# Reworking the end of the projection phase: staging places for V, order of the sync-engine loads, position of the ones memset, and moving the last two third-part subtractions from VectorE to GpSimd

A Trainium2 kernel in raw Bass, reviewed for correctness before it was run.

## The reference

~~~python
import numpy as np
import jax
import jax.numpy as jnp
def _softmax(x, axis=-1):
    return jax.nn.softmax(x, axis=axis)
def _gelu(x):
    return jax.nn.gelu(x, approximate=True)
def _silu(x):
    return jax.nn.silu(x)
def _sigmoid(x):
    return jax.nn.sigmoid(x)
def _layernorm(x, axis=-1, eps=1e-05):
    m = jnp.mean(x, axis=axis, keepdims=True)
    v = jnp.var(x, axis=axis, keepdims=True)
    return (x - m) / jnp.sqrt(v + eps)
def _scatter_add(tgt, idx, src, axis=0):
    return tgt.at[idx].add(src)
def _segment_sum(src, seg, n):
    return jax.ops.segment_sum(src, seg, n)
kernel_name = 'mk_seq_postln_d1_jaxref_r4_0ec9a3'
def setup_inputs(seed: int=0):
    np.random.seed(seed)
    _w = jnp.asarray
    def _L0_attn_setup():
        import jax, jax.numpy as jnp
        import numpy as np
        NUM_HEADS = 32
        MAX_BIAS_LENGTH = 256
        ROPE_BASE = 10000.0
        def _rope_cos_sin(seq_len, head_dim, dtype):
            half = head_dim // 2
            inv_freq = 1.0 / ROPE_BASE ** (jnp.arange(0, half, dtype=jnp.float32) / half)
            t = jnp.arange(seq_len, dtype=jnp.float32)
            freqs = jnp.outer(t, inv_freq)
            return (jnp.cos(freqs).astype(dtype), jnp.sin(freqs).astype(dtype))
        def _apply_rope(x, cos, sin):
            half = x.shape[-1] // 2
            x1, x2 = (x[..., :half], x[..., half:])
            c = cos[None, :, None, :]
            s = sin[None, :, None, :]
            return jnp.concatenate([x1 * c - x2 * s, x1 * s + x2 * c], axis=-1)
        key = jax.random.key(seed)
        ks = jax.random.split(key, 7)
        B, S, Dm = (2, 512, 512)
        std = 1.0 / np.sqrt(Dm)
        return {'hidden_states': jax.random.normal(ks[0], (B, S, Dm), jnp.float32), 'Wq': jax.random.normal(ks[1], (Dm, Dm), jnp.float32) * std, 'Wk': jax.random.normal(ks[2], (Dm, Dm), jnp.float32) * std, 'Wv': jax.random.normal(ks[3], (Dm, Dm), jnp.float32) * std, 'Wo': jax.random.normal(ks[4], (Dm, Dm), jnp.float32) * std, 'learnable_bias': jax.random.normal(ks[5], (NUM_HEADS, MAX_BIAS_LENGTH), jnp.float32) * 0.001, 'softmax_offset': jnp.zeros((NUM_HEADS,), jnp.float32)}
    _L0_attn_in = _L0_attn_setup()
    def _L0_ffn_setup():
        import jax, jax.numpy as jnp
        import numpy as np
        BLOCK = 32
        FP4_MAX = 6.0
        FP4_EMAX = 2.0
        def _quant_dequant_mxfp4(x):
            shape = x.shape
            xb = x.reshape(*shape[:-1], shape[-1] // BLOCK, BLOCK)
            amax = jnp.max(jnp.abs(xb), axis=-1, keepdims=True)
            exp = jnp.floor(jnp.log2(jnp.maximum(amax, jnp.finfo(x.dtype).tiny))) - FP4_EMAX
            scale = jnp.where(amax > 0, jnp.exp2(exp), jnp.ones_like(amax))
            q = jnp.clip(xb / scale, -FP4_MAX, FP4_MAX)
            aq = jnp.abs(q)
            lsb = jnp.where(aq < 2.0, 0.5, jnp.where(aq < 4.0, 1.0, 2.0))
            qr = jnp.round(q / lsb) * lsb
            return (qr * scale).reshape(shape)
        key = jax.random.key(seed)
        k1, k2, k3 = jax.random.split(key, 3)
        B, S, K, N = (4, 512, 512, 512)
        inp = jax.random.normal(k1, (B, S, K), dtype=jnp.float32)
        weight = jax.random.normal(k2, (N, K), dtype=jnp.float32) * (1.0 / np.sqrt(K))
        bias = jax.random.normal(k3, (N,), dtype=jnp.float32) * 0.02
        return {'input': inp, 'weight': weight, 'bias': bias}
    _L0_ffn_in = _L0_ffn_setup()
    _d = {'L0_attn_hidden_states': _L0_attn_in['hidden_states'], 'L0_attn_Wq': _L0_attn_in['Wq'], 'L0_attn_Wk': _L0_attn_in['Wk'], 'L0_attn_Wv': _L0_attn_in['Wv'], 'L0_attn_Wo': _L0_attn_in['Wo'], 'L0_attn_learnable_bias': _L0_attn_in['learnable_bias'], 'L0_attn_softmax_offset': _L0_attn_in['softmax_offset'], 'L0_ffn_weight': _L0_ffn_in['weight'], 'L0_ffn_bias': _L0_ffn_in['bias']}
    _x0 = _d['L0_attn_hidden_states']
    _d['L0_attn_hidden_states'] = jax.random.normal(jax.random.fold_in(jax.random.key(seed), 1), (4, 1024, 512), dtype=_x0.dtype)
    del _x0
    return _d
def reference(L0_attn_hidden_states, L0_attn_Wq, L0_attn_Wk, L0_attn_Wv, L0_attn_Wo, L0_attn_learnable_bias, L0_attn_softmax_offset, L0_ffn_weight, L0_ffn_bias):
    def _L0_attn_ref(hidden_states, Wq, Wk, Wv, Wo, learnable_bias, softmax_offset):
        import jax, jax.numpy as jnp
        import numpy as np
        NUM_HEADS = 32
        MAX_BIAS_LENGTH = 256
        ROPE_BASE = 10000.0
        def _rope_cos_sin(seq_len, head_dim, dtype):
            half = head_dim // 2
            inv_freq = 1.0 / ROPE_BASE ** (jnp.arange(0, half, dtype=jnp.float32) / half)
            t = jnp.arange(seq_len, dtype=jnp.float32)
            freqs = jnp.outer(t, inv_freq)
            return (jnp.cos(freqs).astype(dtype), jnp.sin(freqs).astype(dtype))
        def _apply_rope(x, cos, sin):
            half = x.shape[-1] // 2
            x1, x2 = (x[..., :half], x[..., half:])
            c = cos[None, :, None, :]
            s = sin[None, :, None, :]
            return jnp.concatenate([x1 * c - x2 * s, x1 * s + x2 * c], axis=-1)
        B, S, Dm = hidden_states.shape
        H = NUM_HEADS
        D = Dm // H
        scale = D ** (-0.5)
        q = (hidden_states @ Wq.T).reshape(B, S, H, D)
        k = (hidden_states @ Wk.T).reshape(B, S, H, D)
        v = (hidden_states @ Wv.T).reshape(B, S, H, D)
        cos, sin = _rope_cos_sin(S, D, q.dtype)
        q = _apply_rope(q, cos, sin)
        k = _apply_rope(k, cos, sin)
        q = q.transpose(0, 2, 1, 3)
        k = k.transpose(0, 2, 1, 3)
        v = v.transpose(0, 2, 1, 3)
        scores = jnp.einsum('bhid,bhjd->bhij', q, k) * scale
        i = jnp.arange(S)[:, None]
        j = jnp.arange(S)[None, :]
        diag = i - j
        causal = diag >= 0
        in_band = causal & (diag < MAX_BIAS_LENGTH)
        bias = jnp.where(in_band, learnable_bias[:, jnp.clip(diag, 0, MAX_BIAS_LENGTH - 1)], 0.0)
        scores = scores + bias[None]
        scores = jnp.where(causal[None, None], scores, -jnp.inf)
        off = softmax_offset[None, :, None]
        m = jnp.maximum(jnp.max(scores, axis=-1), off)
        p = jnp.exp(scores - m[..., None])
        denom = jnp.sum(p, axis=-1) + jnp.exp(off - m)
        out = jnp.einsum('bhij,bhjd->bhid', p, v) / denom[..., None]
        out = out.transpose(0, 2, 1, 3).reshape(B, S, Dm)
        return out @ Wo.T
    def _L0_ffn_ref(input, weight, bias):
        import jax, jax.numpy as jnp
        import numpy as np
        BLOCK = 32
        FP4_MAX = 6.0
        FP4_EMAX = 2.0
        def _quant_dequant_mxfp4(x):
            shape = x.shape
            xb = x.reshape(*shape[:-1], shape[-1] // BLOCK, BLOCK)
            amax = jnp.max(jnp.abs(xb), axis=-1, keepdims=True)
            exp = jnp.floor(jnp.log2(jnp.maximum(amax, jnp.finfo(x.dtype).tiny))) - FP4_EMAX
            scale = jnp.where(amax > 0, jnp.exp2(exp), jnp.ones_like(amax))
            q = jnp.clip(xb / scale, -FP4_MAX, FP4_MAX)
            aq = jnp.abs(q)
            lsb = jnp.where(aq < 2.0, 0.5, jnp.where(aq < 4.0, 1.0, 2.0))
            qr = jnp.round(q / lsb) * lsb
            return (qr * scale).reshape(shape)
        orig_shape = input.shape
        a = _quant_dequant_mxfp4(input.reshape(-1, orig_shape[-1]))
        w = _quant_dequant_mxfp4(weight)
        out = jnp.einsum('mk,nk->mn', a, w) + bias
        return out.reshape(*orig_shape[:-1], weight.shape[0])
    x = L0_attn_hidden_states
    x = _layernorm(x + _L0_attn_ref(x, L0_attn_Wq, L0_attn_Wk, L0_attn_Wv, L0_attn_Wo, L0_attn_learnable_bias, L0_attn_softmax_offset), axis=-1)
    x = _layernorm(x + _L0_ffn_ref(x, L0_ffn_weight, L0_ffn_bias), axis=-1)
    return x
_drawn_inputs = setup_inputs
def setup_inputs(seed=0):
    import zlib
    import numpy as np
    out = dict(_drawn_inputs(seed))
    spreads = {'L0_attn_softmax_offset': (0.0, 2.0)}
    factors = {'L0_attn_learnable_bias': 175.54, 'L0_ffn_bias': 4.037}
    for name, (base, spread) in spreads.items():
        noise = np.random.default_rng([zlib.crc32(name.encode()), seed]).standard_normal(out[name].shape)
        drawn = base * np.exp(spread * noise) if base else spread * noise
        out[name] = jnp.asarray(drawn.astype(out[name].dtype))
    for name, factor in factors.items():
        out[name] = (out[name] * factor).astype(out[name].dtype)
    return out
~~~

## The kernel before

This version passed the check below.

Parts that the change does not touch are left out, as marked.

~~~python
from contextlib import ExitStack
import numpy as np
import concourse.bass as bass
from concourse import mybir
FP32 = mybir.dt.float32
FP32R = mybir.dt.float32r
BF16 = mybir.dt.bfloat16
I32 = mybir.dt.int32
ALU = mybir.AluOpType
ACT = mybir.ActivationFunctionType
AX = mybir.AxisListType
P = 128
B, S, DM = 4, 1024, 512
H, D = 32, 16
HALF = D // 2
SCALE = 0.25
assert SCALE == D ** -0.5
BIAS = 256
HG = 4
G = H // HG
TOK = B * S
NK = DM // P
CH = 512
NCH = S // CH
NB = S // P
BAND = 3 * P
EXT = 512
PARTS = 3
STACK = 6 * D
ROWS = STACK + PARTS
VW = 2 * D
VS = D + 1
NEG = -1.0e30
LOWEST = -3.0e38
EPS = 1.0e-5
QBLK = 32
TINY = 2.0 ** -124
Q_PART = (0, 0, 0, 1, 1, 2)
K_DMAS = ((0, 3), (3, 2), (5, 1))
TILES = [(c, J) for c in range(NCH) for J in range(4 * (c + 1))]
NT = len(TILES)
NU = 2 * NT
T_OF_CHUNK = (4, NT)
# ... lines 44 to 51 left out
BANDED = [T for T in range(NT) if band_cols(T)[1]]
NBAND = len(BANDED)
# ... lines 54 to 63 left out
MAX_UNITS = max_units()
NMU = len(MAX_UNITS)
NM = HG * NMU
AHEAD = 2
SPREAD = 22
# ... lines 69 to 71 left out
PV_LEFT, EVAC_LEFT, OT_LEFT = 1, 1, 4
EVAC_0, OT_0, MT_LEFT = 9, 13, 1
W_UNITS = (6, 8, 10, 12)
RING = 3
PBANKS = 5
PAIRS = B * 8
BESIDE_0 = 12
PLACES = 6
FIRST_ORDER = [(0, k) for k in range(NM)] + [(1, k) for k in range(4)] + [(0, "M")] + [(1, k) for k in range(4, NM)]
FIRST_USES = {use: i for i, use in enumerate(FIRST_ORDER)}
FIRST_STEPS = len(FIRST_ORDER)
SEAM = 3
def beside(pair, place):
    slot = (pair - BESIDE_0) * PLACES + place
    slots = (PAIRS - BESIDE_0) * PLACES
    found = [m for m in range(2 * NM) if m * slots // (2 * NM) == slot] if slot >= 0 else []
    assert len(found) < 2
    return found[0] if found else None
def part_turn(pair):
    def buf(pair):
        return pair % 4 if pair < PAIRS - 8 else 1 + 2 * (pair % 2)
    return buf(pair), sum(buf(x) == buf(pair) for x in range(pair))
def v_turn(pair):
    def slot(pair):
        return pair % 2 if pair < PAIRS - 8 else 1
    return slot(pair), sum(slot(x) == slot(pair) for x in range(pair))
def parts_uses(pair):
    return [sum(part_turn(x)[0] == i for x in range(pair)) for i in range(4)]
def v_uses(pair):
    return [sum(v_turn(x)[0] == i for x in range(pair)) for i in range(2)]
def ring_order(first, last):
    order = []
    for b in range(B):
        more = not (last and b >= B - AHEAD)
        for u in range(NU):
            if more:
                order += [(b, k) for ks in units_beside(u) for k in ks]
            if u == MT_LEFT and not (last and b > B - AHEAD):
                order.append((b - 1, "M"))
            if not (first and b == 0) and u == OT_LEFT:
                order.append((b - 1, "O1"))
            if u == OT_0:
                order.append((b, "O0"))
            if last and b == B - 1 and u in W_UNITS:
                order.append((b, f"W{W_UNITS.index(u)}"))
        if last and b == B - 1:
            order.append((b, "O1"))
    return {use: i for i, use in enumerate(order)}
FIRST_GROUP, MIDDLE, LAST_GROUP = range(3)
RING_ORDER = (ring_order(True, False), ring_order(False, False), ring_order(False, True))
PER_GROUP = len(RING_ORDER[MIDDLE])
assert PER_GROUP % RING == 0
BEFORE_1 = FIRST_STEPS + len(RING_ORDER[FIRST_GROUP]) - PER_GROUP
ALL_USES = BEFORE_1 + (G - 1) * PER_GROUP + len(RING_ORDER[LAST_GROUP])
# ... lines 126 to 141 left out
FIRST = 8
# ... lines 143 to 146 left out
LEAD = 5
# ... lines 148 to 154 left out
def build(nc, hT, h, wqT, wkT, wvT, woT, bias, bias_rev, offset, wff, bff, cos, sin, out):
    ctx = ExitStack()
    with ctx:
        def sb(name, shape, dt=FP32):
            return ctx.enter_context(nc.sbuf_tensor(name, shape, dt))
        def sem(name):
            return ctx.enter_context(nc.semaphore(name))
        def dram(name, shape, dt):
            return nc.dram_tensor(name, shape, dt).ap()
# ... lines 164 to 168 left out
        with nc.sbuf_tensor("split", [P, 2, NK * 4, DM], FP32R) as split:
# ... lines 170 to 179 left out
        with nc.sbuf_tensor("rope_tables", [P, 3, CH], FP32) as rope_tables:
# ... lines 181 to 196 left out
        shift_parts = sb("shift_parts", [HG * NB, PARTS, P], BF16)
        shift_rest = sb("shift_rest", [HG * NB, P])
        hT_in3 = sb("hT_in3", [P, CH])
        den = sb("den", [P, 2, 4, HG])
# ... lines 201 to 206 left out
        hT_in = [stack[:, 3, :, :].rearrange("p a t -> p (a t)").bitcast(FP32)[:, 3 * CH:4 * CH]
                 for stack in (q_stack, k_stack)] + [work[:, 3, :], hT_in3[:, :]]
        rope_cos = [rope_tables[:, 0, :], rope_tables[:, 1, :]]
        rope_sin = [o_sb[:, 0, :], o_sb[:, 1, :]]
        arena = probs[:, :, :, :].rearrange("p a b t -> p (a b) t")
        rot = [(arena[:, 0:2, :], arena[:, 8:10, :])[x % 2] for x in range(PAIRS - 2)] + \
            [attn[:, 0:2, :], attn[:, 16:18, :]]
        raw = [(arena[:, 2:4, :], arena[:, 4:6, :], arena[:, 6:8, :])[x % 3] for x in range(PAIRS - 2)] + \
            [attn[:, 2:4, :], attn[:, 18:20, :]]
        rest = arena[:, 10:12, :]
        part_bufs = [stack[:, i, :, :].rearrange("p a t -> p (a t)")[:, 0:PARTS * 2 * CH]
                     .rearrange("p (s a t) -> p s a t", s=PARTS, a=2)
                     for stack in (q_stack, k_stack) for i in (2, 3)]
        v_kept = v_sb[:, :, :, :].rearrange("p r j w -> p r (j w)")[:, :, 0:NB * HG * VS]
        v_in = v_kept.rearrange("p r (j w) -> p r j w", j=NB)
        v_out = v_kept.rearrange("p r (h w) -> p r h w", w=VS)
        ps = ctx.enter_context(nc.psum_tensor("ps", [P, 8, CH], FP32))
        ps_ring = ps[:, 0:RING, :]
        ps_s = ps[:, 3:7, :].rearrange("p (r a) t -> p r a t", r=2)
        ps_o = ps[:, 7, :]
        st3 = [q_stack[:, i, :, :].rearrange("p a t -> p (a t)").bitcast(FP32) for i in range(4)] + \
              [k_stack[:, i, :, :].rearrange("p a t -> p (a t)").bitcast(FP32) for i in range(4)]
        def wide(i, half):
            return st3[i][:, half * W3 * DM:(half + 1) * W3 * DM].rearrange("p (w n) -> p w n", w=W3)
        wo_sb = st3[0].rearrange("p (k n) -> p k n", k=NK)
# ... lines 232 to 235 left out
        x2 = [wide(6, 0), wide(6, 1), wide(7, 0), wide(7, 1)]
        res = [probs[:, 0, 0:2, :], probs[:, 0, 2:4, :]]
        qs = [probs[:, 1, 0:2, :], probs[:, 1, 2:4, :]]
        rounded = probs[:, 2, 0:2, :]
        zv = probs[:, 2, 2:4, :]
        total, mant = work[:, 0:2, :], work[:, 2:4, :]
        aq = [v_sb[:, i].rearrange("p j w -> p (j w)").bitcast(BF16)[:, 0:W3 * DM]
              .rearrange("p (w n) -> p w n", w=W3) for i in range(2)]
        aq_T = [v_sb[:, i].rearrange("p j w -> p (j w)").bitcast(BF16)[:, W3 * DM:2 * W3 * DM]
                .rearrange("p (w n) -> p w n", w=W3) for i in range(2)]
        w_q, w_mant = wide(4, 0), wide(4, 1)
# ... lines 247 to 254 left out
        NQ = DM // QBLK
# ... lines 256 to 357 left out
        def _(sp):
# ... lines 359 to 362 left out
            def load_hT(chunk, kt):
                sp.dma_start(hT_in[kt], hT.rearrange("(k p) t -> p k t", p=P)[:, kt, chunk * CH:(chunk + 1) * CH])\
                    .then_inc(hT_loaded[kt], 16)
            def load_rope(c, r):
                for table, src in ((rope_cos, cos), (rope_sin, sin)):
                    sp.dma_start(table[r], src[:, r, c * CH:(c + 1) * CH]).then_inc(rope_loaded[r], 16)
# ... lines 369 to 373 left out
            load_rope(0, 0)
            load_rope(0, 1)
            sp.wait_ge(w_lo[0], NK)
            sp.dma_start(w_in[2], wkT.rearrange("(k p) n -> p k n", p=P)).then_inc(w_loaded[NK + 1], 16)
# ... lines 378 to 383 left out
            sp.dma_start(ext_q_dram, ext_q).then_inc(ext_stored, 16)
            def load_stack(g, b, buf):
                def rows(scr, s0, ns):
                    return scr[s0:s0 + ns, :, bass.ds(g * HG, HG), b * S:(b + 1) * S]\
                        .rearrange("s d h t -> (s d) h t")
                for r, s in enumerate(Q_PART):
                    sp.dma_start(q_stack[D * r:D * (r + 1), buf, :, :], rows(q_parts, s, 1))\
                        .then_inc(stack_loaded[buf], 16)
                for r, ns in K_DMAS:
                    sp.dma_start(k_stack[D * r:D * (r + ns), buf, :, :], rows(k_parts, 0, ns))\
                        .then_inc(stack_loaded[buf], 16)
            def load_v(g, b, buf):
                sp.dma_start(v_in[:, buf, :, :],
                             v_dram[b * S:(b + 1) * S, bass.ds(g * HG * VS, HG * VS)]
                             .rearrange("(j p) w -> p j w", p=P)).then_inc(v_loaded[buf], 16)
            def skewed(vectors, head, heads):
                return bass.AP(tensor=vectors.tensor, offset=head * EXT,
                               ap=[[1, P], [EXT, heads], [1, BAND]])
            def load_bias_q(g, hl):
                sp.dma_start(bias_q[:, hl:hl + 1, :], skewed(ext_q_dram, g * HG + hl, 1))\
                    .then_inc(bias_q_loaded[hl], 16)
            def load_bias_k(g):
                sp.dma_start(bias_in, skewed(ext_k_dram, g * HG, HG)).then_inc(bias_in_loaded, 16)
            def load_shift(n, buf):
                wait_then_address(shift_split, n + 1)
                for s in range(PARTS):
                    sp.dma_start(q_stack[STACK + s:STACK + s + 1, buf, :, :]
                                 .rearrange("p h (i t) -> p (h i) t", t=P),
                                 shift_parts[:, s, :]).then_inc(shift_loaded[buf], 16)
            def store_parts(done):
                b, c, q = done // 8, done // 4 % 2, done % 4
                dst = (q_parts, k_parts)[q // 2]
                buf = part_turn(done)[0]
                wait_then_address(rot_lo, done + 1)
                for s in range(PARTS):
                    for a in range(2):
                        row = a * HALF + (q % 2) * 4
                        sp.dma_start(
                            dst[s, row:row + 4, :, b * S + c * CH:b * S + (c + 1) * CH]
                            .rearrange("d h t -> (d h) t"),
                            part_bufs[buf][:, s, a, :]).then_inc(parts_stored[buf], 16)
            def wait_parts(pairs):
                for i in range(4):
                    sp.wait_ge(parts_stored[i], FIRST + 96 * parts_uses(pairs)[i])
            def loads_beside(b, q):
                if (b, q) == (1, 1):
                    sp.wait_ge(ones_set, 1)
                    sp.wait_ge(w_lo[1], NK)
                    wait_parts(8)
                    load_stack(0, 0, 0)
                    sp.wait_ge(ext_stored, 16 * 2)
                    for hl in range(HG):
                        load_bias_q(0, hl)
                    load_bias_k(0)
                if (b, q) == (2, 2):
                    wait_parts(16)
                    load_stack(0, 1, 1)
                if (b, q) == (3, 2):
                    wait_parts(24)
                    load_stack(0, 2, 2)
                if (b, q) == (3, 4):
                    sp.wait_ge(v_stored[0], FIRST + 16 * v_uses(24)[0])
                    sp.wait_ge(v_stored[1], FIRST + 16 * v_uses(8)[1])
                    load_v(0, 0, 0)
                if (b, q) == (3, 1):
                    load_shift(0, 0)
            for b in range(B):
                for pair in range(8):
                    c, q = pair // 4, pair % 4
                    slot = v_turn(8 * b + pair)[0]
                    wait_then_address(v_ready, FIRST + b * 8 + pair + 1)
                    sp.dma_start(
                        v_dram[b * S + c * CH + q * P:b * S + c * CH + (q + 1) * P, :]
                        .rearrange("p (h w) -> p h w", w=VS), v_out[:, slot]).then_inc(v_stored[slot], 16)
                    chunk, done = 2 * b + c, 8 * b + pair
                    if q == 1 and chunk < 2 * B - 1:
                        sp.wait_ge(hT_lo, NK * (chunk + 1))
                        for kt in range(NK):
                            load_hT(chunk + 1, kt)
                    if q == 3 and chunk < 2 * B - 1 or q == 0 and chunk:
                        sp.wait_ge(raw_read_dve, FIRST + done)
                        sp.wait_ge(sin_ready, FIRST + done)
                        load_rope((c + 1) % 2 if q == 3 else c, (done - 1) % 2)
                    if b or pair:
                        store_parts(8 * b + pair - 1)
                    loads_beside(b, pair)
            store_parts(PAIRS - 1)
            wait_parts(PAIRS)
            for i in range(2):
                sp.wait_ge(v_stored[i], FIRST + 16 * v_uses(PAIRS)[i])
            load_shift(1, 1)
            def phase2(g, kind):
                last = kind == LAST_GROUP
                for b in range(B):
                    n = g * B + b
                    more = not (last and b >= B - AHEAD)
                    wait_then_address(scored, FIRST + n * NU)
                    if not (last and b >= 1):
                        gs, bs = ahead(g, b, 3)
                        load_stack(gs, bs, bs)
                    if last and b == 2:
                        sp.dma_start(wff_sb, wff.rearrange("(k p) n -> p k n", p=P)).then_inc(wff_loaded, 16)
                        sp.dma_start(bff_in, bff.partition_broadcast(PARTS)).then_inc(bff_loaded, 16)
# ... lines 487 to 494 left out
                    if b == 1 and not last:
                        for hl in range(HG):
                            wait_then_address(ring_read, Use(g, b, (hl + 1) * NMU - 1, kind).before + 1)
                            load_bias_q(g + 1, hl)
                    if more:
# ... lines 500 to 521 left out
        def _(pe):
# ... lines 523 to 526 left out
            def maxima(g, b, ks, use_of):
                for k in ks:
# ... lines 529 to 534 left out
                    pe.matmul(ps_ring[:, use.bank, 0:c1 - c0], q_stack[0:STACK, b, hl, I * P:(I + 1) * P],
                              k_stack[0:STACK, b, hl, c0:c1], start=True, stop=True).then_inc(ring_filled, 1)
            def scores(g, b, n, u, between):
                c, J, i0, w = tile_cols(u // 2)
                if u == 0:
                    if isinstance(n, int) and n == 3:
                        pe.wait_ge(ones_set, 5)
                    pe.wait_ge(shift_loaded[b], 16 * PARTS * (g + 1))
                    pe.wait_ge(bias_split, 3 * (g + 1))
# ... lines 544 to 548 left out
                for hh in range(2):
                    hl = 2 * (u % 2) + hh
                    mm = pe.matmul(ps_s[:, u % 2, hh, 0:w], k_stack[0:ROWS, b, hl, J * P:(J + 1) * P],
                                   q_stack[0:ROWS, b, hl, i0:i0 + w], start=not in_bank,
                                   stop=bool(in_bank or not bw), skip_group_check=bool(in_bank))
                    if bw and not in_bank:
                        for s in range(2):
                            rhs = bias_r[g % 2][:, s, hl, b0:b0 + bw]
                            mm = pe.matmul(ps_s[:, u % 2, hh, 0:bw], ident_r[:, :], rhs,
                                           start=False, stop=(s == 1))
# ... lines 559 to 561 left out
            def pv(g, b, n, T):
                c, J, i0, w = tile_cols(T)
                pe.wait_ge(exp_done, FIRST + n * NU + 2 * T + 2)
                if T == 0:
                    pe.wait_ge(v_loaded[b % 2], 16 * (g * 2 + b // 2 + 1))
                if J == 0:
                    pe.wait_ge(o_copied, FIRST + n * 2 + c)
                for hl in range(HG):
                    mm = pe.matmul(ps_o[VW * hl:VW * hl + VS, i0 - CH * c:CH],
                                   v_in[:, b % 2, J, VS * hl:VS * (hl + 1)], probs[:, T % 3, hl, 0:w],
                                   start=(J == 0), stop=(T + 1 in T_OF_CHUNK))
                mm.then_inc(pv_done, 1)
            def transpose_out(n, c, use):
                pe.wait_ge(o_copied, FIRST + n * 2 + c + 1)
                wait_use(use)
                for i in range(4):
                    mm = pe.transpose(ps_ring[:, use.bank, i * P:(i + 1) * P],
                                      o_sb[:, c, i * P:(i + 1) * P], ident[:, :])
                mm.then_inc(ring_filled, 1)
            def transpose_shift(n, use):
                pe.wait_ge(shift_steps, 4 * n + 2)
                wait_use(use)
                pe.transpose(ps_ring[0:HG * NB, use.bank, 0:P], shift[:, :], ident[:, :]).then_inc(ring_filled, 1)
            def transpose_weight(kt, use):
                pe.wait_ge(wq_steps, 24)
# ... lines 587 to 614 left out
            def begin(tile):
                if tile >= PBANKS:
# ... lines 617 to 619 left out
                    else:
                        pe.wait_ge(raw_ready, FIRST + old // 3 + 1)
                        pe.wait_ge(raw_read_dve, FIRST + old // 3 + 1)
            for chunk in range(2 * B):
                for kt in range(NK):
# ... lines 625 to 664 left out
            pe.wait_ge(v_ready, FIRST + 32)
            pe.wait_ge(raw_read_dve, FIRST + 32)
            pe.wait_ge(ones_set, 4)
            def phase2(g, kind):
                last = kind == LAST_GROUP
# ... lines 670 to 749 left out
        def _(act):
            start_counters(act, [raw_ready, v_ready, exp_done, o_copied, at_evac, a_evac, out_ready])
            def take_up(n):
# ... lines 753 to 755 left out
                if n >= 3:
                    act.wait_ge(rot_ready, FIRST + 2 * (n - 2))
                if bank < 7:
                    act.activation(raw[n], ps[:, bank:bank + 2, :], ACT.Copy).then_inc(raw_ready, 1)
                else:
                    act.activation(raw[n][:, 0, :], ps[:, 7, :], ACT.Copy)
                    act.activation(raw[n][:, 1, :], ps[:, RING, :], ACT.Copy).then_inc(raw_ready, 1)
            def take_values(n):
                act.wait_ge(proj_done, 3 * n + 3)
                slot, turn = v_turn(n)
                act.wait_ge(v_stored[slot], FIRST + 16 * turn)
                act.activation(v_out[:, slot, :, 0:D],
                               ps[:, RING + (3 * n + 2) % PBANKS, :].rearrange("p (h d) -> p h d", d=D), ACT.Copy)\
                    .then_inc(v_ready, 1)
            def first_part(n):
                buf, turn = part_turn(n)
                act.wait_ge(rot_ready, FIRST + 2 * n + 2)
                act.wait_ge(parts_stored[buf], FIRST + 96 * turn)
                act.activation(part_bufs[buf][:, 0, :, :], rot[n], ACT.Copy).then_inc(rot_hi, 1)
            def second_part(n):
                act.wait_ge(rest_ready, n + 1)
                act.activation(part_bufs[part_turn(n)[0]][:, 1, :, :], rest, ACT.Copy).then_inc(rot_mid, 1)
            act.wait_ge(ones_set, 3)
            def weight_hi(w, kt):
                if w == 0:
                    act.wait_ge(w_loaded[kt], 16)
                elif kt == 0:
                    act.wait_ge(w_loaded[NK if w == 2 else NK + 1], 16)
                act.activation(w_r[:, 0, w, kt, :], w_in[{0: 0, 2: 1, 1: 2}[w]][:, kt, :], ACT.Copy,
                               scale=1.0 if w else SCALE).then_inc(w_hi[w], 1)
            def operand_hi(chunk, kt):
                act.wait_ge(hT_loaded[kt], 16 * (chunk + 1))
                if chunk and kt < NK - 1:
                    act.wait_ge(hT_left, (NK - 1) * (chunk - 1) + kt + 1)
                elif chunk:
                    act.wait_ge(proj_done, 12 * chunk)
                act.activation(hT_r[:, 0, kt, :], hT_in[kt], ACT.Copy).then_inc(hT_hi, 1)
            for kt in range(NK):
                weight_hi(0, kt)
                operand_hi(0, kt)
            for w in (2, 1):
                for kt in range(NK):
                    weight_hi(w, kt)
            for done in range(PAIRS):
                more = done // 4 + 1 < 2 * B
                if done % 4 == 3 and more:
                    operand_hi(done // 4 + 1, 3)
                take_up(done)
                if done:
                    second_part(done - 1)
                take_values(done)
                if done % 4 == 2 and more:
                    operand_hi(done // 4 + 1, 0)
                if done < PAIRS - 1:
                    first_part(done)
                if done % 4 == 2 and more:
                    operand_hi(done // 4 + 1, 1)
                    operand_hi(done // 4 + 1, 2)
            def exp_unit(g, b, n, u):
# ... lines 815 to 817 left out
                if n == 0 and u == 4:
                    act.wait_ge(rot_lo, 32)
                pr = u % 2
                act.activation(probs[:, (u // 2) % 3, 2 * pr:2 * pr + 2, 0:w], ps_s[:, pr, :, 0:w],
# ... lines 822 to 846 left out
            act.wait_ge(zero_set, 1)
            act.wait_ge(raw_read_dve, FIRST + 32)
            seed(0, 0)
            def phase2(g, kind):
                last = kind == LAST_GROUP
                for b in range(B):
                    n = g * B + b
                    for u in range(NU):
                        exp_unit(g, b, n, u)
                        if n == 0 and u == 0:
                            first_part(PAIRS - 1)
                        if n == 0 and u == 2:
                            second_part(PAIRS - 1)
                        if n == 0 and u == 4:
                            for k in range(AHEAD):
                                exp_off(k, k)
                        seed_after(g, n, u, (g,) if b < B - 1 else () if last else (g + 1,))
                        if (b or kind != FIRST_GROUP) and u == EVAC_LEFT:
                            copy_out(n - 1, 1, NT)
                        if u == EVAC_0:
                            copy_out(n, 0, T_OF_CHUNK[0])
                    if not (last and b >= B - AHEAD):
                        exp_off(n + 2, (b + 2) % B)
                    if last and b == B - 1:
                        copy_out(n, 1, NT)
            groups(act, phase2)
            def copy_attn_T(s, par):
# ... lines 874 to 913 left out
        def _(pool):
            start_counters(pool, [sin_ready, a_ready])
            pool.memset(ext_k[:, 0:P], 0.0).then_inc(ext_zeroed, 1)
            pool.memset(ext_k[:, P + BIAS:EXT], NEG).then_inc(ext_zeroed, 1)
            pool.memset(ext_q[:, 0:P - 1], NEG).then_inc(ext_zeroed, 1)
            pool.memset(ext_q[:, P - 1 + BIAS:EXT], 0.0).then_inc(ext_zeroed, 1)
            pool.memset(ident[:, :], 0.0).then_inc(ident_set, 1)
            pool.wait_ge(ident_set, 1)
            pool.affine_select(out=ident[:, :], in_=ident[:, :], compare_op=ALU.not_equal, fill=1.0,
                               base=0, pattern=[[-1, P]], channel_multiplier=1).then_inc(ident_ready, 1)
            pool.wait_ge(ident_ready, 1)
            pool.tensor_copy(ident16[:, :], ident[:, :]).then_inc(ident_ready, 1)
            pool.wait_ge(ident_ready, 2)
            pool.memset(k_stack[STACK:ROWS, 0:2, :, :], 1.0).then_inc(ones_set, 1)
            pool.wait_ge(ones_set, 1)
            for r in range(2):
                pool.memset(v_out[:, r, :, D:VS], 1.0).then_inc(ones_set, 1)
            pool.memset(mx[:, :, :, :, :], LOWEST).then_inc(ident_ready, 1)
            pool.memset(eps[:, :], EPS).then_inc(ident_ready, 1)
            pool.memset(zero[:, :], 0.0).then_inc(zero_set, 1)
            pool.tensor_copy(ident_r[:, :], ident[:, :]).then_inc(ident_ready, 1)
            def turn_by_sine(b, pair):
                c, q = pair // 4, pair % 4
                turned = raw[b * 8 + pair]
                pool.wait_ge(raw_ready, FIRST + b * 8 + pair + 1)
                pool.wait_ge(rope_loaded[q % 2], 32 * (2 * b + c + 1))
                pool.tensor_tensor(turned, turned, rope_sin[q % 2].unsqueeze(1).broadcast_to([P, 2, CH]),
                                   ALU.mult).then_inc(sin_ready, 1)
            def operand_lo(chunk, kt):
                pool.wait_ge(hT_hi, NK * chunk + kt + 1)
                pool.tensor_tensor(hT_r[:, 1, kt, :], hT_in[kt], hT_r[:, 0, kt, :].bitcast(FP32),
                                   ALU.subtract).then_inc(hT_lo, 1)
            def take_bias(g, par):
                pool.wait_ge(bias_in_loaded, 16 * (g + 1))
                hi, lo = bias_r[par][:, 0, :, :], bias_r[par][:, 1, :, :]
                pool.tensor_copy(hi, bias_in[:, 0:2, ::-1]).then_inc(bias_split, 1)
                pool.wait_ge(bias_split, 3 * g + 1)
                pool.tensor_tensor(lo, bias_in[:, 0:2, ::-1], hi.bitcast(FP32), ALU.subtract)\
                    .then_inc(bias_split, 1)
                pool.tensor_copy(bias_s[:, par, :, :], bias_in[:, 2:HG, ::-1])\
                    .then_inc(bias_split, 1)
            for kt in range(NK):
                operand_lo(0, kt)
            for b in range(B):
                for pair in range(8):
                    turn_by_sine(b, pair)
                    chunk = 2 * b + pair // 4 + 1
                    if pair % 4 == 2 and chunk < 2 * B:
                        for kt in range(NK):
                            operand_lo(chunk, kt)
                    if pair == 0 and b >= 2:
                        pool.wait_ge(sin_ready, FIRST + 8 * b + 1)
                    if (b, pair) == (2, 0):
                        take_bias(0, 0)
                        pool.wait_ge(bias_split, 3)
                    if (b, pair) == (3, 0):
                        for i in (0, 2):
                            pool.wait_ge(parts_stored[i], FIRST + 96 * parts_uses(24)[i])
                        pool.memset(k_stack[STACK:ROWS, 2, :, :], 1.0).then_inc(ones_set, 1)
                        pool.wait_ge(ones_set, 4)
            pool.wait_ge(sin_ready, FIRST + 32)
            pool.wait_ge(rot_lo, 32)
            pool.wait_ge(parts_stored[3], FIRST + 96 * parts_uses(PAIRS)[3])
            pool.memset(k_stack[STACK:ROWS, 3, :, :], 1.0).then_inc(ones_set, 1)
            pool.wait_ge(ones_set, 5)
            for g in range(1, G):
                take_bias(g, g % 2)
            pool.wait_ge(ring_read, Use(G - 1, 1, NM - 1, LAST_GROUP).before + 1)
            pool.memset(ones_bf, 1.0).then_inc(ones_bf_set, 1)
            pool.wait_ge(ring_read, ALL_USES)
# ... lines 984 to 1009 left out
        def _(dve):
            start_counters(dve, [raw_read_dve, rot_ready, y_read, z_read])
            for w in (0, 2, 1):
                for kt in range(NK):
                    dve.wait_ge(w_hi[w], kt + 1)
                    dve.scalar_tensor_tensor(w_r[:, 1, w, kt, :], w_in[{0: 0, 2: 1, 1: 2}[w]][:, kt, :],
                                             1.0 if w else SCALE, w_r[:, 0, w, kt, :].bitcast(FP32),
                                             ALU.mult, ALU.subtract).then_inc(w_lo[w], 1)
            def max_unit(g, k, par, use):
                I, c0, c1 = MAX_UNITS[k % NMU]
# ... lines 1020 to 1024 left out
                if k % NMU == 0:
                    dve.wait_ge(bias_q_loaded[hl], 16 * (g + 1))
                ins = None
                if far > 0:
# ... lines 1029 to 1054 left out
            def split_shifts(n, use):
# ... lines 1056 to 1058 left out
                dve.wait_ge(shift_steps, 4 * n + 3)
                dve.tensor_tensor(shift_rest[:, :], src, shift_parts[:, 0, :], ALU.subtract).then_inc(ring_read, 1)
                dve.wait_ge(ring_read, use.before + 1)
                dve.tensor_copy(shift_parts[:, 1, :], shift_rest[:, :]).then_inc(shift_steps, 1)
                dve.wait_ge(shift_steps, 4 * n + 4)
                dve.tensor_tensor(shift_parts[:, 2, :], shift_rest[:, :], shift_parts[:, 1, :],
                                  ALU.subtract).then_inc(shift_split, 1)
            def normalise(g, b, n, c, use):
                f = n * 2 + c
# ... lines 1068 to 1077 left out
                dve.tensor_tensor(dst.rearrange("p i (h d) -> p i h d", h=HG), o[:, :, :, 0:D],
                                  rden[:, c].unsqueeze(3).broadcast_to([P, 4, HG, D]),
                                  ALU.mult).then_inc(ring_read, 1)
            def third_part(pair):
                buf = part_turn(pair)[0]
                dve.wait_ge(rot_mid, pair + 1)
                dve.tensor_tensor(part_bufs[buf][:, 2, :, :], rest, part_bufs[buf][:, 1, :, :],
                                  ALU.subtract).then_inc(rot_lo, 1)
                dve.wait_ge(rot_lo, pair + 1)
            def by_cosine(n):
                bank = RING + 3 * n % PBANKS
# ... lines 1089 to 1093 left out
                if bank < 7:
                    dve.tensor_tensor(rot[n], ps[:, bank:bank + 2, :],
                                      cosines.unsqueeze(1).broadcast_to([P, 2, CH]), ALU.mult)\
                        .then_inc(raw_read_dve, 1)
                else:
                    dve.tensor_tensor(rot[n][:, 0, :], ps[:, 7, :], cosines, ALU.mult)
                    dve.tensor_tensor(rot[n][:, 1, :], ps[:, RING, :], cosines, ALU.mult).then_inc(raw_read_dve, 1)
            def rotate(n):
                dve.wait_ge(raw_read_dve, FIRST + n + 1)
                dve.wait_ge(sin_ready, FIRST + n + 1)
                for a, op in ((0, ALU.subtract), (1, ALU.add)):
                    dve.tensor_tensor(rot[n][:, a, :], rot[n][:, a, :], raw[n][:, 1 - a, :],
                                      op).then_inc(rot_ready, 1)
            def take_rest(n):
                dve.wait_ge(rot_ready, FIRST + 2 * n + 2)
                dve.wait_ge(rot_hi, n + 1)
                dve.tensor_tensor(rest, rot[n], part_bufs[part_turn(n)[0]][:, 0, :, :],
                                  ALU.subtract).then_inc(rest_ready, 1)
            def maximum(pair, place):
                m = beside(pair, place) if pair < PAIRS else None
# ... lines 1114 to 1123 left out
            for n in range(PAIRS):
                if n == BESIDE_0 - 1:
                    dve.wait_ge(off_loaded, 16)
                    dve.tensor_scalar(neg_off[:, :], off[:, :], -1.0, None, ALU.mult).then_inc(neg_off_ready, 1)
                    dve.wait_ge(neg_off_ready, 1)
                    dve.wait_ge(ident_ready, 4)
                last = n == PAIRS - 1
                by_cosine(n)
                maximum(n, 4)
                maximum(n, 5)
                maximum(n + 1, 0)
                rotate(n)
                maximum(n + 1, 1)
                if n:
                    third_part(n - 1)
                if last:
                    dve.wait_ge(v_ready, FIRST + 32)
                    seam(0)
                maximum(n + 1, 2)
                take_rest(n)
                maximum(n + 1, 3)
            for k in range(1, SEAM):
                seam(k)
            third_part(PAIRS - 1)
            dve.wait_ge(sin_ready, FIRST + 32)
            MASK = 0x7F800000
            ROUND = 1.5 * 2.0 ** 22
            def by_block(t):
                return t.rearrange("p w (q e) -> p (w q) e", e=QBLK)
            def per_block(t, par):
                return t[:, par * W3 * NQ:(par + 1) * W3 * NQ]
            def spread(t, par):
                return per_block(t, par).unsqueeze(2).broadcast_to([P, W3 * NQ, QBLK])
# ... lines 1157 to 1201 left out
            def bias_parts():
# ... lines 1203 to 1210 left out
                own(0, bff_part).then_inc(bff_steps, 1)
                dve.tensor_tensor(bff_rest, bff_in, bff_part, ALU.subtract).then_inc(bff_steps, 1)
                dve.wait_ge(bff_steps, 3)
                dve.tensor_copy(bff_part, bff_rest).then_inc(bff_steps, 1)
                dve.wait_ge(bff_steps, 4)
                own(1, bff_part).then_inc(bff_steps, 1)
                dve.tensor_tensor(bff_in, bff_rest, bff_part, ALU.subtract).then_inc(bff_steps, 1)
                dve.wait_ge(bff_steps, 6)
                own(2, bff_in).then_inc(bff_steps, 1)
# ... lines 1220 to 1338 left out
def kernel(**inputs):
# ... lines 1340 to 1355 left out
    args = {k: nc.dram_tensor(k, list(v.shape), FP32, kind="ExternalInput").ap() for k, v in arrays.items()}
    out = nc.dram_tensor("out", [TOK, DM], FP32, kind="ExternalOutput").ap()
# ... lines 1358 to 1361 left out
~~~

## The change

The change shortens the hand-over from the projection phase to the attention phase. V gets three places in `v_sb`, so stores alternate between two of them to the end and the first V load has a place of its own. Rope tables and stacks are requested earlier, and the long memset of the ones rows moves behind the first operand splits. GpSimd takes over the third bf16 part of pairs 30 and 31, so VectorE goes straight on to the attention maxima.

~~~diff
--- before.py
+++ after.py
@@ -91,11 +91,9 @@
     def buf(pair):
         return pair % 4 if pair < PAIRS - 8 else 1 + 2 * (pair % 2)
     return buf(pair), sum(buf(x) == buf(pair) for x in range(pair))
 def v_turn(pair):
-    def slot(pair):
-        return pair % 2 if pair < PAIRS - 8 else 1
-    return slot(pair), sum(slot(x) == slot(pair) for x in range(pair))
+    return pair % 2, pair // 2
 def parts_uses(pair):
     return [sum(part_turn(x)[0] == i for x in range(pair)) for i in range(4)]
 def v_uses(pair):
     return [sum(v_turn(x)[0] == i for x in range(pair)) for i in range(2)]
@@ -216,11 +214,12 @@
         rest = arena[:, 10:12, :]
         part_bufs = [stack[:, i, :, :].rearrange("p a t -> p (a t)")[:, 0:PARTS * 2 * CH]
                      .rearrange("p (s a t) -> p s a t", s=PARTS, a=2)
                      for stack in (q_stack, k_stack) for i in (2, 3)]
-        v_kept = v_sb[:, :, :, :].rearrange("p r j w -> p r (j w)")[:, :, 0:NB * HG * VS]
-        v_in = v_kept.rearrange("p r (j w) -> p r j w", j=NB)
-        v_out = v_kept.rearrange("p r (h w) -> p r h w", w=VS)
+        v_flat = v_sb[:, :, :, :].rearrange("p r j w -> p (r j w)")
+        v_places = [v_flat[:, i * NB * HG * VS:(i + 1) * NB * HG * VS] for i in range(3)]
+        v_in = [v_places[i].rearrange("p (j w) -> p j w", j=NB) for i in (0, 2)]
+        v_out = [v_places[i].rearrange("p (h w) -> p h w", w=VS) for i in (1, 2)]
         ps = ctx.enter_context(nc.psum_tensor("ps", [P, 8, CH], FP32))
         ps_ring = ps[:, 0:RING, :]
         ps_s = ps[:, 3:7, :].rearrange("p (r a) t -> p r a t", r=2)
         ps_o = ps[:, 7, :]
@@ -392,9 +391,9 @@
                 for r, ns in K_DMAS:
                     sp.dma_start(k_stack[D * r:D * (r + ns), buf, :, :], rows(k_parts, 0, ns))\
                         .then_inc(stack_loaded[buf], 16)
             def load_v(g, b, buf):
-                sp.dma_start(v_in[:, buf, :, :],
+                sp.dma_start(v_in[buf],
                              v_dram[b * S:(b + 1) * S, bass.ds(g * HG * VS, HG * VS)]
                              .rearrange("(j p) w -> p j w", p=P)).then_inc(v_loaded[buf], 16)
             def skewed(vectors, head, heads):
                 return bass.AP(tensor=vectors.tensor, offset=head * EXT,
@@ -426,45 +425,45 @@
                 for i in range(4):
                     sp.wait_ge(parts_stored[i], FIRST + 96 * parts_uses(pairs)[i])
             def loads_beside(b, q):
                 if (b, q) == (1, 1):
-                    sp.wait_ge(ones_set, 1)
+                    sp.wait_ge(ones_set, 3)
                     sp.wait_ge(w_lo[1], NK)
                     wait_parts(8)
                     load_stack(0, 0, 0)
                     sp.wait_ge(ext_stored, 16 * 2)
                     for hl in range(HG):
                         load_bias_q(0, hl)
                     load_bias_k(0)
-                if (b, q) == (2, 2):
+                if (b, q) == (2, 1):
                     wait_parts(16)
                     load_stack(0, 1, 1)
-                if (b, q) == (3, 2):
+                if (b, q) == (3, 1):
                     wait_parts(24)
                     load_stack(0, 2, 2)
                 if (b, q) == (3, 4):
-                    sp.wait_ge(v_stored[0], FIRST + 16 * v_uses(24)[0])
-                    sp.wait_ge(v_stored[1], FIRST + 16 * v_uses(8)[1])
+                    for i in range(2):
+                        sp.wait_ge(v_stored[i], FIRST + 16 * v_uses(8)[i])
                     load_v(0, 0, 0)
-                if (b, q) == (3, 1):
+                if (b, q) == (3, 2):
                     load_shift(0, 0)
             for b in range(B):
                 for pair in range(8):
                     c, q = pair // 4, pair % 4
+                    chunk, done = 2 * b + c, 8 * b + pair
+                    if q == 3 and chunk < 2 * B - 1 or q == 0 and chunk:
+                        sp.wait_ge(raw_read_dve, FIRST + done)
+                        sp.wait_ge(sin_ready, FIRST + done)
+                        load_rope((c + 1) % 2 if q == 3 else c, (done - 1) % 2)
                     slot = v_turn(8 * b + pair)[0]
                     wait_then_address(v_ready, FIRST + b * 8 + pair + 1)
                     sp.dma_start(
                         v_dram[b * S + c * CH + q * P:b * S + c * CH + (q + 1) * P, :]
-                        .rearrange("p (h w) -> p h w", w=VS), v_out[:, slot]).then_inc(v_stored[slot], 16)
-                    chunk, done = 2 * b + c, 8 * b + pair
+                        .rearrange("p (h w) -> p h w", w=VS), v_out[slot]).then_inc(v_stored[slot], 16)
                     if q == 1 and chunk < 2 * B - 1:
                         sp.wait_ge(hT_lo, NK * (chunk + 1))
                         for kt in range(NK):
                             load_hT(chunk + 1, kt)
-                    if q == 3 and chunk < 2 * B - 1 or q == 0 and chunk:
-                        sp.wait_ge(raw_read_dve, FIRST + done)
-                        sp.wait_ge(sin_ready, FIRST + done)
-                        load_rope((c + 1) % 2 if q == 3 else c, (done - 1) % 2)
                     if b or pair:
                         store_parts(8 * b + pair - 1)
                     loads_beside(b, pair)
             store_parts(PAIRS - 1)
@@ -567,9 +566,9 @@
                 if J == 0:
                     pe.wait_ge(o_copied, FIRST + n * 2 + c)
                 for hl in range(HG):
                     mm = pe.matmul(ps_o[VW * hl:VW * hl + VS, i0 - CH * c:CH],
-                                   v_in[:, b % 2, J, VS * hl:VS * (hl + 1)], probs[:, T % 3, hl, 0:w],
+                                   v_in[b % 2][:, J, VS * hl:VS * (hl + 1)], probs[:, T % 3, hl, 0:w],
                                    start=(J == 0), stop=(T + 1 in T_OF_CHUNK))
                 mm.then_inc(pv_done, 1)
             def transpose_out(n, c, use):
                 pe.wait_ge(o_copied, FIRST + n * 2 + c + 1)
@@ -763,9 +762,9 @@
             def take_values(n):
                 act.wait_ge(proj_done, 3 * n + 3)
                 slot, turn = v_turn(n)
                 act.wait_ge(v_stored[slot], FIRST + 16 * turn)
-                act.activation(v_out[:, slot, :, 0:D],
+                act.activation(v_out[slot][:, :, 0:D],
                                ps[:, RING + (3 * n + 2) % PBANKS, :].rearrange("p (h d) -> p h d", d=D), ACT.Copy)\
                     .then_inc(v_ready, 1)
             def first_part(n):
                 buf, turn = part_turn(n)
@@ -774,9 +773,8 @@
                 act.activation(part_bufs[buf][:, 0, :, :], rot[n], ACT.Copy).then_inc(rot_hi, 1)
             def second_part(n):
                 act.wait_ge(rest_ready, n + 1)
                 act.activation(part_bufs[part_turn(n)[0]][:, 1, :, :], rest, ACT.Copy).then_inc(rot_mid, 1)
-            act.wait_ge(ones_set, 3)
             def weight_hi(w, kt):
                 if w == 0:
                     act.wait_ge(w_loaded[kt], 16)
                 elif kt == 0:
@@ -795,8 +793,9 @@
                 operand_hi(0, kt)
             for w in (2, 1):
                 for kt in range(NK):
                     weight_hi(w, kt)
+            act.wait_ge(ones_set, 2)
             for done in range(PAIRS):
                 more = done // 4 + 1 < 2 * B
                 if done % 4 == 3 and more:
                     operand_hi(done // 4 + 1, 3)
@@ -854,14 +853,14 @@
                     for u in range(NU):
                         exp_unit(g, b, n, u)
                         if n == 0 and u == 0:
                             first_part(PAIRS - 1)
-                        if n == 0 and u == 2:
-                            second_part(PAIRS - 1)
                         if n == 0 and u == 4:
                             for k in range(AHEAD):
                                 exp_off(k, k)
                         seed_after(g, n, u, (g,) if b < B - 1 else () if last else (g + 1,))
+                        if n == 0 and u == 1:
+                            second_part(PAIRS - 1)
                         if (b or kind != FIRST_GROUP) and u == EVAC_LEFT:
                             copy_out(n - 1, 1, NT)
                         if u == EVAC_0:
                             copy_out(n, 0, T_OF_CHUNK[0])
@@ -923,12 +922,10 @@
                                base=0, pattern=[[-1, P]], channel_multiplier=1).then_inc(ident_ready, 1)
             pool.wait_ge(ident_ready, 1)
             pool.tensor_copy(ident16[:, :], ident[:, :]).then_inc(ident_ready, 1)
             pool.wait_ge(ident_ready, 2)
-            pool.memset(k_stack[STACK:ROWS, 0:2, :, :], 1.0).then_inc(ones_set, 1)
-            pool.wait_ge(ones_set, 1)
             for r in range(2):
-                pool.memset(v_out[:, r, :, D:VS], 1.0).then_inc(ones_set, 1)
+                pool.memset(v_out[r][:, :, D:VS], 1.0).then_inc(ones_set, 1)
             pool.memset(mx[:, :, :, :, :], LOWEST).then_inc(ident_ready, 1)
             pool.memset(eps[:, :], EPS).then_inc(ident_ready, 1)
             pool.memset(zero[:, :], 0.0).then_inc(zero_set, 1)
             pool.tensor_copy(ident_r[:, :], ident[:, :]).then_inc(ident_ready, 1)
@@ -953,8 +950,10 @@
                 pool.tensor_copy(bias_s[:, par, :, :], bias_in[:, 2:HG, ::-1])\
                     .then_inc(bias_split, 1)
             for kt in range(NK):
                 operand_lo(0, kt)
+            pool.memset(k_stack[STACK:ROWS, 0:2, :, :], 1.0).then_inc(ones_set, 1)
+            pool.wait_ge(ones_set, 3)
             for b in range(B):
                 for pair in range(8):
                     turn_by_sine(b, pair)
                     chunk = 2 * b + pair // 4 + 1
@@ -970,8 +969,14 @@
                         for i in (0, 2):
                             pool.wait_ge(parts_stored[i], FIRST + 96 * parts_uses(24)[i])
                         pool.memset(k_stack[STACK:ROWS, 2, :, :], 1.0).then_inc(ones_set, 1)
                         pool.wait_ge(ones_set, 4)
+            for n in (PAIRS - 2, PAIRS - 1):
+                pool.wait_ge(rot_ready, FIRST + 2 * PAIRS)
+                pool.wait_ge(rot_mid, n + 1)
+                buf = part_turn(n)[0]
+                pool.tensor_tensor(part_bufs[buf][:, 2, :, :], rest, part_bufs[buf][:, 1, :, :],
+                                   ALU.subtract).then_inc(rot_lo, 1)
             pool.wait_ge(sin_ready, FIRST + 32)
             pool.wait_ge(rot_lo, 32)
             pool.wait_ge(parts_stored[3], FIRST + 96 * parts_uses(PAIRS)[3])
             pool.memset(k_stack[STACK:ROWS, 3, :, :], 1.0).then_inc(ones_set, 1)
@@ -1133,19 +1138,19 @@
                 maximum(n, 5)
                 maximum(n + 1, 0)
                 rotate(n)
                 maximum(n + 1, 1)
-                if n:
+                if n and not last:
                     third_part(n - 1)
                 if last:
                     dve.wait_ge(v_ready, FIRST + 32)
                     seam(0)
+                    dve.wait_ge(rot_lo, PAIRS - 1)
                 maximum(n + 1, 2)
                 take_rest(n)
                 maximum(n + 1, 3)
             for k in range(1, SEAM):
                 seam(k)
-            third_part(PAIRS - 1)
             dve.wait_ge(sin_ready, FIRST + 32)
             MASK = 0x7F800000
             ROUND = 1.5 * 2.0 ** 22
             def by_block(t):
~~~

## The check

The check is the build for the chip, then a run in the instruction-level simulator with its race detector on. The run must end, and the outputs must be finite and agree with the reference within bounds. The ways it can end:

A. it passes
B. a data race: two accesses to the same memory (SBUF, PSUM or DRAM) that nothing orders, a PSUM bank conflict among them
C. a semaphore race: a wait that different increments can meet, or an increment or clear that is not ordered with a wait and can change what the wait sees
D. deadlock or hang: instructions wait on each other for ever, whether the build finds the cycle, the simulator stops, or the run times out
E. NaN or inf turns up in an output or on the way
F. wrong values: finite, but they differ from the reference by more than the check allows
G. a read of memory that was never written or still holds another tile's data, or an access out of bounds
H. the build refuses the kernel: no space, an operand or instruction that the hardware rules do not allow, or a check of the builder such as low-precision accumulation
I. the chip stops the program with an error

## The review, before the run

**V places.** Each place is 8·4·17 = 544 words, so three need 1632. `aq` and `aq_T` span 2·`W3`·`DM` bf16 per half; the two-row `res` and `total` views imply `W3` = 2, which gives 1024 words per half and 2048 in all. The places fit.
- `v_in[0]` (words 0–543) overlaps neither `v_out`. The first load therefore needs only batch 0 in DRAM: `v_uses(8)` is 4 and 4.
- `v_in[1]` is `v_out[1]`. SP waits for `v_uses(PAIRS)`, 16 and 16, before phase 2 begins.
- In the final phase, place 0 still meets only `aq[0]`/`aq_T[0]`, and place 2 only `aq[1]`/`aq_T[1]`, as before.
- `take_values` waits `FIRST + 16 * turn` with turn = pair//2, so one store per semaphore is in flight. That avoids the shared-semaphore trap in the Trainium skill's DMA page.

**Rope loads before the V store.** At q==3 and q==0 the waits cover pairs up to done-1, and table (done-1)%2 is the one just released. `by_cosine(done-1)` and `turn_by_sine(done-1)` depend on V and part stores that SP issued in earlier iterations. No cycle.

**Earlier stacks.** At (2,1), `wait_parts(16)` asks 4 uses per buffer. Pair 16's store may already be in flight, but `first_part(16)` waited for those same 4 uses. At (3,1), 6 uses each; pair 24 uses buffer 1 and waited for its 6. Buffers 0 and 2 are idle from pair 24. `load_shift(0, 0)` one trip later still precedes the seam.

**ones_set.** The V memsets give 1 and 2, `k_stack` gives 3, and 4 and 5 are unchanged. ACT needs 2 before `take_values`; SP needs 3 before `load_stack(0, 0, 0)`. Increment 3 is not ordered after ACT's wait for 2. All three come from Pool in program order, the same pattern as `sin_ready`, where Pool may run ahead of VectorE's wait. The GPSIMD page says consecutive Pool instructions do not synchronise the cores, but nothing reads across cores here. The old early memset kept its values to phase 2, so nothing else writes those rows.

**Third parts on Pool.** VectorE now does pairs 0–29, Pool 30 and 31.
- Increment order on `rot_lo`: Pool waits `rot_ready` 72, which follows `rotate(31)`, which follows VectorE's own `dve.wait_ge(rot_lo, pair + 1)` at 30. Increments from the two engines cannot swap.
- Pair 30: `rot_mid` 31 carries `take_rest(30)` and `second_part(30)`. `part_bufs[1]` is free because `first_part(30)` waited on its store.
- Overwrite of `rest`: `dve.wait_ge(rot_lo, PAIRS - 1)` stands before `take_rest(31)`.
- Pair 31: `rot_mid` 32 follows `rest_ready` 32. ACT waits `rot_lo` 32 at u==4; `rest` is overwritten at u==5, in `probs[:, 2, 2:4, :]`.
- SP's `store_parts` of pairs 30 and 31 waits 31 and 32, unchanged.
- Operands match VectorE's; Pool already reads and writes arena data in `turn_by_sine`, and writes bf16 in `ident16`.

**Least trusted: the seam.** ACT now blocks in `second_part(31)` after unit 1 instead of unit 2. That needs `take_rest(31)`, hence `seam(0)`, `rot_lo` 31 and `first_part(31)`.
- `first_part(31)` runs after `exp_unit` 0, and `rot_lo` 31 needs nothing from phase 2.
- With units 0 and 1 exponentiated and `seed_after` for unit 1 issued before the block, ACT's own signals let PE go as far as scores for unit 3. By its name and position, `seam(0)` needs only the maxima beside unit 0.
- VectorE no longer waits for `rot_mid` 32, which removes one dependency.
- The body of `seam` is not shown; that is the remaining doubt, with Pool's undrained 3-partition memset second.

**Numerics.** Same subtraction, same dtypes, same values.

Chances: A 81%, B 4%, C 5%, D 4%, E 0.5%, F 1.5%, G 1.5%, H 2%, I 0.5%.
Forecast: A

## The result

The version failed with a data race.

~~~text
RaceCondition: Serialization hazard (Pool instruction with Q7 core 6 writing SBUF partitions 96-111 then Pool instruction with Q7 core 0 writing SBUF partitions 96-111): the earlier instruction is Pool instruction #22 and engine Pool is only synchronized with Pool instructions through #12 when the current instruction issues; two Q7 cores both reading, or both writing, the same 16 SBUF partitions at the same time can corrupt data and hang the Pool engine (seen on trn2 hardware). Make the Pool engine wait for the earlier instruction's completion before it issues the current one.
Earlier instruction:
I-17363 :  PL TensorTensor wait:S[hT_hi]>=4 out=[dt.float32r@split_set+15872:[[16384, 128], [1, 512]]] in=[dt.float32@hT_in3_set:[[512, 128], [1, 512]], dt.float32@split_set+7680:[[16384, 128], [1, 512]]] op=AluOpType.subtract  update:S[hT_lo]++1
Current instruction:
I-17364 :  PL Memset out=[dt.bfloat16@k_stack_set+1572864:[[16384, 3], [1, 8192]]] mode=Const constant=16256  update:S[ones_set]++1
~~~

## The repair

A later version passed the same check. Against the failing version:

~~~diff
--- before.py
+++ after.py
@@ -945,18 +945,19 @@
                 hi, lo = bias_r[par][:, 0, :, :], bias_r[par][:, 1, :, :]
                 pool.tensor_copy(hi, bias_in[:, 0:2, ::-1]).then_inc(bias_split, 1)
                 pool.wait_ge(bias_split, 3 * g + 1)
                 pool.tensor_tensor(lo, bias_in[:, 0:2, ::-1], hi.bitcast(FP32), ALU.subtract)\
                     .then_inc(bias_split, 1)
                 pool.tensor_copy(bias_s[:, par, :, :], bias_in[:, 2:HG, ::-1])\
                     .then_inc(bias_split, 1)
             for kt in range(NK):
                 operand_lo(0, kt)
+            pool.wait_ge(hT_lo, NK)
             pool.memset(k_stack[STACK:ROWS, 0:2, :, :], 1.0).then_inc(ones_set, 1)
             pool.wait_ge(ones_set, 3)
             for b in range(B):
                 for pair in range(8):
                     turn_by_sine(b, pair)
                     chunk = 2 * b + pair // 4 + 1
                     if pair % 4 == 2 and chunk < 2 * B:
                         for kt in range(NK):
                             operand_lo(chunk, kt)
~~~

## Why

The fault is in the new place of one Pool memset. After the change the code reads:

`for kt in range(NK): operand_lo(0, kt)`, then `pool.memset(k_stack[STACK:ROWS, 0:2, :, :], 1.0).then_inc(ones_set, 1)`, then `pool.wait_ge(ones_set, 3)`.

The wait after the memset holds back what follows. Nothing between the last subtraction and the memset makes Pool wait for that subtraction.

`STACK` is 6·16 = 96 and `ROWS` is 99, so the memset covers three partitions from 96. The message says that Q7 core 0 writes them. The instruction before it is `operand_lo(0, 3)`, a subtraction over 128 partitions, in which core 6 writes partitions 96–111. Core 0 can finish its own share of that subtraction and start the memset while core 6 is still writing. Two cores are then writing one group of 16 partitions, which is the hazard reported.

The numbers fit. Pool's instructions back from the memset are four `operand_lo`, the `ident_r` copy, the memsets of `zero`, `eps` and `mx`, and two `v_out` memsets. The tenth before `operand_lo(0, 3)` is therefore the `ident16` copy. If the last subtraction is #22, the copy is #12. Its completion is what `pool.wait_ge(ident_ready, 2)` waits for, which agrees with "only synchronized with Pool instructions through #12".

The waits on `hT_hi` in between do not help. ScalarE raises that semaphore, and its first-chunk `operand_hi` waits only on `hT_loaded`, so it says nothing about Pool's progress.

The version before the change had the memset directly after `pool.wait_ge(ident_ready, 2)` and directly before `pool.wait_ge(ones_set, 1)`, so it was fenced on both sides. The move kept the rear fence and lost the front one.

The repair is the single line `pool.wait_ge(hT_lo, NK)` before the memset. In the lines shown only `operand_lo` raises `hT_lo`, by 1 each, and at that point it has been called `NK` = 4 times. The value 4 therefore means that all four subtractions are complete on all cores. Each core takes its instructions in order, so the six Pool instructions between #12 and the subtractions are finished too. This is a cure: the order is now enforced on the engine.

The rest of the change has nothing to do with the failure. The three V places, the earlier rope and stack loads, the two third parts on Pool, the seam order and the new `ones_set` counts all stay in the version that passed, which differs by this one line.

Three things are not settled. The message does not say why core 0 serves a memset that starts at partition 96. It names partition groups and no shared bytes; the printed operands are in different tensors. How often the two cores would really meet is also unknown. Moving the memset back to its old place, with its rear wait and the old `ones_set` counts, would restore both fences, but give up the later start (not run).

## On a chip

It can fail there, by the tool message: two Q7 cores writing the same 16 partitions at once "can corrupt data and hang the Pool engine (seen on trn2 hardware)". The Trainium skill's page "GPSIMD Engine Reference" supports the overlap in time, since a core starts the next Pool instruction when its own share is done. That core 0 takes this memset rests on the message alone; nothing shown says how often it would strike.

## The review in hindsight

The review came close to the cause and dismissed it: "The GPSIMD page says consecutive Pool instructions do not synchronise the cores, but nothing reads across cores here." It weighed a stale read as the only harm, and did not ask whether a core could serve partitions other than 16k to 16k+15. It then listed "Pool's undrained 3-partition memset second" among the places of least trust, yet gave B 4%.

That each core serves only its own partitions could have been doubted before any run. The GPSIMD page's reach table gives core 0 access to partitions 96–111. The same page, however, describes ordinary work as each core on its own partitions, so the page alone does not prove the hazard.

The code gave the stronger hint. All three ones-row memsets were fenced on both sides in the version before the change. The first stood between `pool.wait_ge(ident_ready, 2)` and `pool.wait_ge(ones_set, 1)`. The second follows `pool.wait_ge(sin_ready, FIRST + 8 * b + 1)` and precedes `pool.wait_ge(ones_set, 4)`. The third follows `pool.wait_ge(sin_ready, FIRST + 32)` and precedes `pool.wait_ge(ones_set, 5)`. Asking which wait now stands directly before the moved memset gives none.

The review checked the values of `ones_set` for other engines, but not what orders the memset against Pool's own previous instruction. Its findings on V places, rope order, third parts and seam agree with the later passing run.

## What to carry to other kernels

When a Pool instruction moves, check that the waits on both sides of its new place cover its new neighbours (the old wait for `ident_ready` 2, carried along, would not have covered the subtractions), and check which Pool instructions are known complete when it issues. A Pool instruction on a few partitions starting above 0 may be served by a different Q7 core than the one that serves those partitions in a 128-partition instruction, as the message gives core 0 and core 6 for partitions 96–111 here. Two cores writing the same group of 16 partitions at the same time is a hazard even when no instruction reads the other's output, and program order on Pool does not prevent it. A wait on a semaphore that another engine raises helps only if that increment depends on the Pool work in question.
